# A change to a kernel

A Trainium2 kernel in raw Bass. Each change is traced through the code before it is run; then its result is given, and at the end why.

## The inputs

The reference program's inputs, by name, type and shape:

~~~text
x: float32 [128, 64, 1024]
itok_B_0_7: int32 [128]
itok_B_2182_4065: int32 [128]
itok_B_78_3631: int32 [128]
_lenS: int32 [128]
L0_cond_W_sess: float32 [8, 64, 128]
L0_cond_b_sess: float32 [8, 128]
L0_cond_W2: float32 [128, 64]
L0_cond_b2: float32 [64]
L1_cond_log_dt: float32 [64]
L1_cond_C: float32 [64, 64, 2]
L1_cond_log_A_real: float32 [64, 64]
L1_cond_A_imag: float32 [64, 64]
L1_cond_D: float32 [64]
~~~

## The kernel

This version passes the check below. Parts that the changes do not touch are left out, as marked.

~~~python
import math
from contextlib import ExitStack
import concourse.bass as bass
from concourse import mybir
ALU = mybir.AluOpType
ACT = mybir.ActivationFunctionType
AX_X = mybir.AxisListType.X
F32 = mybir.dt.float32
F16 = mybir.dt.float16
I32 = mybir.dt.int32
P = 128
SCALE = 256.0
UNSCALE = 1.0 / (SCALE * SCALE)
MAGIC = 12582912.0
TWO_PI_PARTS = (6.28125, 0.0019353071795864769)
LN2_PARTS = (0.693359375, -2.12194440054691e-04)
HALF_PI = math.pi / 2
PI_BELOW = 3.1415925
def build_cond_residual(
    nc: bass.Bass,
    x: bass.AP,
    session_ids: bass.AP,
# ... lines 23 to 35 left out
):
    B, H, T = x.shape
    S, _, HID = W_sess.shape
    N = A_imag.shape[1]
    assert B == P and HID == P and 2 * H == P and 2 * N == P
    HALF = T // 2
    PAIRS = B // 2
    NB = T // P
    TA = TB = 32
    LOW, HIGH = 4, 8
    TIMES = 2 * (LOW + HIGH)
    assert TA * TB == T and HALF == 512 and LOW * HIGH == TA == TB
    KROW = T + P
    x1_dram = nc.dram_tensor("x1_scratch", (H, B, T), F32).ap()
    k_scratch = nc.dram_tensor("k_halves", (2, H, KROW), F16)
    k_dram = k_scratch.ap()
    NX = 8
    NS = 4
    NT = 4
    AHEAD = 2
    with ExitStack() as ctx:
        def sb(name, shape, dt):
            return ctx.enter_context(nc.sbuf_tensor(name, shape, dt))
        def sem(name):
            return ctx.enter_context(nc.semaphore(name))
        psum = ctx.enter_context(nc.psum_tensor("psum", [P, 8, HALF], F32))
# ... lines 62 to 64 left out
        part_index = sb("part_index", [P, 1], F32)
        sid_i = sb("sid_i", [P, B], I32)
        cnt_i = sb("cnt_i", [P, B], I32)
        seq_i = sb("seq_i", [P, B], I32)
        len_i = sb("len_i", [P, 1], I32)
# ... lines 70 to 79 left out
        onehot = sb("onehot", [S, B], F32)
        bs_sb = sb("bs_sb", [S, HID], F32)
# ... lines 82 to 91 left out
        parT = sb("parT", [P, 4, H], F32)
        ex = sb("ex", [P, 2, H], F32)
        small = sb("small", [P, 28, H], F32)
        expo = sb("expo", [P, 4, H], F32)
        times = sb("times", [P, TIMES], F32)
        tab_im = sb("tab_im", [P, H, TIMES], F32)
# ... lines 98 to 104 left out
        is_top = sb("is_top", [P, 1], F32)
        is_bottom = sb("is_bottom", [P, 1], F32)
# ... lines 107 to 109 left out
        is_last = sb("is_last", [TA, 1], F32)
# ... lines 111 to 119 left out
        s_ids = sem("s_ids")
        s_par = sem("s_par")
        s_wraw = sem("s_wraw")
        s_small = sem("s_small")
        s_iota = sem("s_iota")
# ... lines 125 to 127 left out
        s_onehot = sem("s_onehot")
        s_biasmm = sem("s_biasmm")
# ... lines 130 to 134 left out
        s_par2 = sem("s_par2")
        s_parT = sem("s_parT")
        s_tables = sem("s_tables")
        s_coef = sem("s_coef")
        s_pool = sem("s_pool")
        s_parC = sem("s_parC")
        s_ang = sem("s_ang")
        s_trig = sem("s_trig")
        s_gmat = sem("s_gmat")
        s_kmm = sem("s_kmm")
# ... lines 145 to 170 left out
        def hid_banks(j):
            return psum[:, 2 * j:2 * j + 2, :]
        def mlp_banks(s):
            return psum[:, 4 + 2 * (s % 2):6 + 2 * (s % 2), :]
        def flat(banks):
            return banks.rearrange("p a n -> p (a n)")
        def turn_bank(q):
            return psum[:, q, :]
        def y_banks(h):
            return psum[:, 2 + 2 * (h % 2):4 + 2 * (h % 2), :].rearrange("p a n -> p (a n)")
        mask = psum[:, 6:8, :].rearrange("p a n -> p (a n)")
        small_col = {}
        def sm(name):
            if name not in small_col:
                small_col[name] = len(small_col)
            return small[:, small_col[name], :]
        kpsum = psum[0:TA, 4:8, :].rearrange("p a n -> p (a n)").rearrange("p (h b) -> p h b", b=TB)
        STEPS = PAIRS // NX
        K_STEP = 5
        POOL_TURN = 4
        POOL_PAIR = POOL_TURN * NX
        CSTEPS = H // NX
        block = ctx.enter_context(nc.Block())
        @block.sync
        def _(sp):
            for j in range(2):
                sp.dma_start(ws_raw[j * H:(j + 1) * H, :, :], W_sess.rearrange("s c d -> c s d")).then_inc(s_wraw, 16)
            def load_x(p, slot):
                sp.dma_start(xt[:, slot, :], x[bass.ds(2 * p, 2)].rearrange("b c t -> (b c) t")).then_inc(x_loaded[slot], 16)
            def store_x1(p, slot):
                for j in range(2):
                    sp.dma_start(x1_dram[:, bass.ds(2 * p + j, 1), :].rearrange("c b t -> (c b) t"),
                                 xt[j * H:(j + 1) * H, slot, :]).then_inc(x1_stored[slot], 16)
            def stage1_step(i, first, last):
                for s in range(NX):
                    p = i * NX + s
                    sp.wait_ge(x1_ready, p + 1)
                    store_x1(p, s)
                    if not (last and s > 0):
                        nxt = (s + NX - 1) % NX
                        if not (first and s == 0):
                            sp.wait_ge(x1_stored[nxt], 32 * (i + (1 if s > 0 else 0)))
                            load_x(p + NX - 1, nxt)
            def store_kernel():
                sp.wait_ge(s_zeros, 1)
                sp.wait_ge(s_ksplit, 2)
                for half, src in enumerate((k_hi, k_lo)):
                    sp.dma_start(k_dram[half, :, 0:T].rearrange("h (a b) -> a h b", b=TB), src[:]).then_inc(s_kstored, 16)
                    sp.dma_start(k_dram[half, :, T:KROW], zeros16[:]).then_inc(s_kstored, 16)
            for s in range(NX):
# ... lines 221 to 228 left out
            def load_toeplitz(h, slot):
                row = k_dram[:, bass.ds(h, 1), :]
                sp.dma_start(toep[:, slot % NT, :, :], bass.AP(k_scratch, row.offset, [[1, P], [H * KROW, 2], [1, T]])
                             ).then_inc(t_loaded[slot % NT], 16)
            def load_channel(h, slot):
                sp.dma_start(xt[:, slot, :], x1_dram[bass.ds(h, 1)].rearrange("a b t -> (a b) t")).then_inc(c_loaded[slot], 16)
            def store_out(h, slot):
                sp.dma_start(out[:, bass.ds(h, 1), :].rearrange("b a t -> (b a) t"), xt[:, slot, :]).then_inc(out_stored[slot], 16)
            def stage2_step(i, first, last):
                for s in range(NX):
                    h = i * NX + s
                    sp.wait_ge(out_ready, h + 1)
                    store_out(h, s)
                    if not (last and s > 0) and not (first and s == 0):
                        nxt = (s + NX - 1) % NX
                        sp.wait_ge(out_stored[nxt], 16 * (i + (1 if s > 0 else 0)))
                        load_channel(h + NX - 1, nxt)
                    if not (last and s + NT >= NX):
                        load_toeplitz(h + NT, s)
# ... lines 248 to 261 left out
        def _(pool):
            nc.gpsimd.iota(iota_t[:], pattern=[[1, T]], base=0, channel_multiplier=0,
                           allow_small_or_imprecise_dtypes=True).then_inc(s_iota, 1)
            at = 0
            for unit in (1, TB):
                for step_, n in ((unit, LOW), (unit * LOW, HIGH)):
                    nc.gpsimd.iota(times[:, at:at + n], pattern=[[-step_, n]], base=step_ * (n - 1), channel_multiplier=0,
                                   allow_small_or_imprecise_dtypes=True).then_inc(s_iota, 1)
                    at += n
            nc.gpsimd.iota(part_index[:], pattern=[[0, 1]], base=0, channel_multiplier=1,
                           allow_small_or_imprecise_dtypes=True).then_inc(s_iota, 1)
            nc.gpsimd.memset(ident[:], 0.0).then_inc(s_ident0, 1)
            pool.wait_ge(s_ident0, 1)
            nc.gpsimd.affine_select(out=ident[:], in_=ident[:], compare_op=ALU.not_equal, fill=1.0, base=0,
                                    pattern=[[-1, P]], channel_multiplier=1).then_inc(s_ident, 1)
            done = [0]
            def link(ins):
                done[0] += 1
                ins.then_inc(s_pool, 1)
                pool.wait_ge(s_pool, done[0])
            mul = lambda o, a, b: nc.gpsimd.tensor_tensor(o, a, b, ALU.mult)
            add = lambda o, a, b: nc.gpsimd.tensor_tensor(o, a, b, ALU.add)
            line = lambda o, a, m, c: nc.gpsimd.tensor_scalar(o, a, m, c, ALU.mult, ALU.add)
            def over_times(v):
                return (v.unsqueeze(2).to_broadcast([P, H, TIMES]), times[:].unsqueeze(1).to_broadcast([P, H, TIMES]))
            pool.wait_ge(s_ang, 1)
            mul(tab_re[:], *over_times(sm("re")))
            link(mul(tab_im[:], *over_times(sm("im"))))
            link(line(tab_k[:], tab_im[:], 1.0 / (2.0 * math.pi), MAGIC))
# ... lines 291 to 293 left out
            link(add(tab_im[:], tab_im[:], tab_k[:]))
            nc.gpsimd.tensor_scalar(tab_im[:], tab_im[:], PI_BELOW, -PI_BELOW, ALU.min, ALU.max).then_inc(s_tables, 1)
            pool.wait_ge(s_trig, 6)
            link(mul(tab_c[:], tab_c[:], tab_c[:]))
            mul(tab_im[:], tab_im[:], tab_re[:])
            link(line(tab_c[:], tab_c[:], -2.0, 1.0))
            link(mul(tab_c[:], tab_c[:], tab_re[:]))
            b_low, b_high, a_low, a_high = (slice(0, LOW), slice(LOW, LOW + HIGH), slice(LOW + HIGH, 2 * LOW + HIGH),
                                            slice(2 * LOW + HIGH, TIMES))
            scaled = lambda o, a, m: nc.gpsimd.tensor_scalar(o, a, m, 1.0, ALU.mult, ALU.mult)
            u, v, w, z = (low[:, k] for k in range(4))
            def over_high(dst, high):
                shape = [P, H, HIGH, LOW]
                spread_low = lambda t: t.unsqueeze(2).to_broadcast(shape)
                spread_high = lambda t: t[:, :, high].unsqueeze(3).to_broadcast(shape)
                split = lambda t: t.rearrange("p h (x y) -> p h x y", y=LOW)
                mul(split(dst), spread_low(u), spread_high(tab_c))
                link(mul(split(outer[:]), spread_low(v), spread_high(tab_im)))
                return add(dst, dst, outer[:])
            scaled(u, tab_c[:, :, b_low], is_top[:, 0:1])
            scaled(w, tab_im[:, :, b_low], is_bottom[:, 0:1])
            scaled(v, tab_c[:, :, b_low], is_bottom[:, 0:1])
            link(scaled(z, tab_im[:, :, b_low], is_top[:, 0:1]))
            add(u, u, w)
            link(nc.gpsimd.tensor_tensor(v, v, z, ALU.subtract))
            link(over_high(emat[:], b_high))
            pool.wait_ge(s_coef, 1)
            per_mode = lambda t: sm(t).unsqueeze(2).to_broadcast([P, H, LOW])
            mul(u, tab_c[:, :, a_low], per_mode("gp"))
            mul(w, tab_im[:, :, a_low], per_mode("gq"))
            mul(v, tab_c[:, :, a_low], per_mode("gq"))
            link(mul(z, tab_im[:, :, a_low], per_mode("gp")))
            add(u, u, w)
            link(nc.gpsimd.tensor_tensor(v, v, z, ALU.subtract))
            over_high(gmat[:], a_high).then_inc(s_gmat, 1)
            pool.wait_ge(s_gmat, 1)
            def copy_scales(i):
                nc.gpsimd.tensor_copy(scale_now[:], channel_scale[:, bass.ds(i * NX, NX)]).then_inc(scale_copied, 1)
            def split_hi(i, s):
                p = i * NX + s
                pool.wait_ge(x_loaded[s], 16 * (i + 1))
                pool.wait_ge(h_ready, 2 * (p - NS) + 2)
                if s == 0:
                    pool.wait_ge(scale_copied, i - POOL_TURN + 1)
                pool.sem_inc(pool_passed, 1)
                nc.gpsimd.tensor_scalar(xs[H:P, s % NS, 1, :], xt[H:P, s, :], scale_now[H:P, s:s + 1], 1.0,
                                        ALU.mult, ALU.mult).then_inc(hi_by_pool, 1)
            def step(i, first):
                if not first:
                    pool.wait_ge(hi_by_pool, NX * i - POOL_PAIR)
                copy_scales(i)
                for s in range(NX):
                    split_hi(i, s)
            step(POOL_TURN, True)
            with pool.Fori(POOL_TURN + 1, STEPS) as i:
                step(i, False)
        @block.scalar
        def _(act):
            for ap, src in ((par[:, 0:N], log_A_real), (par[:, N:2 * N], A_imag),
                            (par[:, 2 * N:4 * N], C.rearrange("h n z -> h (n z)")), (ex[:, 0, :], log_dt.partition_broadcast(P))):
                act.dma_start(ap, src).then_inc(s_par, 16)
            for ap, src in ((sid_i, session_ids), (cnt_i, channel_counts), (seq_i, seq_lens)):
                act.dma_start(ap[:], src.partition_broadcast(P)).then_inc(s_ids, 16)
            act.dma_start(len_i[:], conv_lens.rearrange("(b a) -> b a", a=1)).then_inc(s_ids, 16)
            act.dma_start(bs_sb[:], b_sess).then_inc(s_small, 16)
            act.dma_start(w2_sb[:], W2).then_inc(s_small, 16)
            for j in range(2):
                act.dma_start(b2_col[j * H:(j + 1) * H, :], b2.rearrange("(s a) -> s a", a=1)).then_inc(s_small, 16)
            act.dma_start(d_all[:], D.partition_broadcast(TA)).then_inc(s_small, 16)
            def split_hi(i, s, j, first):
                p = i * NX + s
                q = slice(j * H, (j + 1) * H)
                act.wait_ge(x_loaded[s], 16 * (i + 1))
                if not (first and s < NS):
                    act.wait_ge(h_ready, 2 * (p - NS) + 2)
                act.sem_inc(act_passed, 1)
                nc.scalar.activation(xs[q, s % NS, j, :], xt[q, s, :], ACT.Copy,
                                     scale=channel_scale[q, bass.ds(p, 1)]).then_inc(hi_by_act[j], 1)
            def step(i, first, last):
                for s in range(NX):
                    p = i * NX + s
                    for j in range(2):
                        act.wait_ge(h_ready, 2 * p + j + 1)
                        if j == 0 and not (first and s < 2):
                            act.wait_ge(o_ready, p - 1)
                        act.sem_inc(act_passed, 1)
                        nc.scalar.activation(hid[:, s % 2, j, :], flat(hid_banks(j)), ACT.Gelu,
                                             bias=bias_all[:, bass.ds(2 * p + j, 1)],
                                             scale=UNSCALE).then_inc(gelu_done, 1)
                        over, slot = divmod(s + AHEAD + 1, NX)
                        static = isinstance(i, int)
                        if not (last and over) and (j == 0 or static and p + AHEAD + 1 < POOL_PAIR):
                            split_hi(i + over, slot, j, first and not over)
            act.wait_ge(s_scale, 1)
            for s in range(AHEAD + 1):
                for j in range(2):
                    split_hi(0, s, j, True)
            act.wait_ge(s_bias, 1)
            step(0, True, False)
            step(1, False, False)
            act.wait_ge(s_ang, 1)
            nc.scalar.activation(sm("t_step"), sm("t_step_arg"), ACT.Tanh).then_inc(s_trig, 1)
            act.wait_ge(s_tables, 1)
            nc.scalar.activation(tab_re[:], tab_re[:], ACT.Exp).then_inc(s_trig, 1)
            nc.scalar.activation(sm("sin_half"), sm("half_arg"), ACT.Sin).then_inc(s_trig, 1)
            nc.scalar.activation(sm("cos_half"), sm("half_arg_c"), ACT.Sin).then_inc(s_trig, 1)
            nc.scalar.activation(tab_c[:], tab_im[:], ACT.Sin, scale=0.5).then_inc(s_trig, 1)
            nc.scalar.activation(tab_im[:], tab_im[:], ACT.Sin).then_inc(s_trig, 1)
            for i in range(2, POOL_TURN):
                step(i, False, False)
            with act.Fori(POOL_TURN, STEPS - 1) as i:
                step(i, False, False)
            step(STEPS - 1, False, True)
            def split_hi(i, s, first):
                h = i * NX + s
                for q in range(2):
                    act.wait_ge(turned, 2 * h + q + 1)
                    if q == 0 and not (first and s < 2):
                        act.wait_ge(conv_done, h - 1)
                    nc.scalar.activation(u_hi[:, s % 2, q * (NB // 2):(q + 1) * (NB // 2), :].rearrange("p k b -> p (k b)"),
                                         turn_bank(q), ACT.Copy, scale=SCALE).then_inc(u_hi_done, 1)
            def unscale(h, s, first):
                act.wait_ge(conv_done, h + 1)
                if not (first and s < 2):
                    act.wait_ge(out_ready, h - 1)
                y = y_banks(s)
                nc.scalar.activation(ys[:, s % 2, :], bass.AP(y.tensor, y.offset + T - 1, [y.ap[0], [-1, T]]), ACT.Copy, scale=UNSCALE).then_inc(y_scaled, 1)
            def step2(i, first, last):
                for s in range(NX):
                    if s < NX - 1:
                        split_hi(i, s + 1, first)
                    elif not last:
                        split_hi(i + 1, 0, False)
                    unscale(i * NX + s, s, first)
# ... lines 428 to 433 left out
        def _(dve):
            chain = [0]
            def link(ins):
                chain[0] += 1
                ins.then_inc(s_chain, 1)
                dve.wait_ge(s_chain, chain[0])
            V = nc.vector
            V.memset(zeros16[:], 0.0).then_inc(s_zeros, 1)
            dve.wait_ge(s_par, 64)
            c_parts = par[:, 2 * N:4 * N].rearrange("h (n z) -> h n z", z=2)
            for k, v in enumerate((par[:, 0:N], par[:, N:2 * N], c_parts[:, :, 0], c_parts[:, :, 1])):
                ins = V.tensor_copy(par2[:, k], v.unsqueeze(1).to_broadcast([H, 2, N]))
            ins.then_inc(s_par2, 1)
            dve.wait_ge(s_ids, 64)
            dve.wait_ge(s_iota, 6)
            V.tensor_copy(chan_of_part[0:H, :], part_index[0:H, :])
            V.tensor_scalar(chan_of_part[H:P, :], part_index[H:P, :], float(-H), None, ALU.add)
            V.tensor_copy(sid_f[:], sid_i[:])
# ... lines 452 to 458 left out
            link(V.tensor_copy(seq_min_i[:], seq_min[:, 0:1]))
            V.tensor_scalar(onehot[:], sid_f[0:S, :], part_index[0:S, 0:1], None, ALU.is_equal).then_inc(s_onehot, 1)
            V.tensor_scalar(w_offset_f[:], sid_f[0:1, :], float(S - 1), 0.0, ALU.min, ALU.max)
            link(V.tensor_scalar(live[:], cnt_f[:], chan_of_part[:, 0:1], SCALE, ALU.is_gt, ALU.mult))
            V.tensor_scalar(w_offset[:], w_offset_f[:], 2.0 * HID, None, ALU.mult).then_inc(s_offset, 1)
            for j in range(2):
                q = slice(j * H, (j + 1) * H)
                ins = V.tensor_copy(channel_scale[q, :], live[q, :].rearrange("p (n j) -> p n j", j=2)[:, :, j])
            ins.then_inc(s_scale, 1)
            dve.wait_ge(s_wraw, 32)
            link(V.tensor_scalar(w_tab[:, :, 0, :], ws_raw[:], SCALE, None, ALU.mult))
            V.scalar_tensor_tensor(out=w_tab[:, :, 1, :], in0=ws_raw[:], scalar=SCALE, in1=w_tab[:, :, 0, :],
                                   op0=ALU.mult, op1=ALU.subtract).then_inc(s_wsplit, 1)
            dve.wait_ge(s_biasmm, 1)
            V.tensor_copy(bias_all[:], psum[:, 7, 0:B]).then_inc(s_bias, 1)
            V.tensor_scalar(is_bottom[:], part_index[:], float(N), None, ALU.is_ge)
            V.tensor_scalar(is_top[:], part_index[:], float(N), None, ALU.is_lt)
            V.tensor_scalar(is_last[:], part_index[0:TA, :], float(TA - 1), None, ALU.is_equal)
            dve.wait_ge(s_parT, 1)
            V.tensor_copy(parT[:], psum[:, 6, 0:4 * H].rearrange("p (k h) -> p k h", k=4)).then_inc(s_parC, 1)
            dve.wait_ge(s_parC, 1)
            dve.wait_ge(s_par, 64)
            link(V.tensor_copy(ex[:, 1, :], parT[:, 0, :]))
            v = ex[:]
            k = expo[:, 0:2, :]
            acc = expo[:, 2:4, :]
            link(V.tensor_scalar(k, v, 1.0 / math.log(2.0), MAGIC, ALU.mult, ALU.add))
            link(V.tensor_scalar(k, k, -MAGIC, None, ALU.add))
            for part in LN2_PARTS:
                link(V.scalar_tensor_tensor(out=v, in0=k, scalar=-part, in1=v, op0=ALU.mult, op1=ALU.add))
            link(V.tensor_scalar(acc, v, 1.0 / math.factorial(7), 1.0 / math.factorial(6), ALU.mult, ALU.add))
            for n in range(5, -1, -1):
                link(V.tensor_tensor(acc, acc, v, ALU.mult))
                link(V.tensor_scalar(acc, acc, 1.0 / math.factorial(n), None, ALU.add))
            link(V.tensor_scalar(v.bitcast(I32), k, 127.0, float(1 << 23), ALU.add, ALU.mult))
            link(V.tensor_tensor(ex[:], acc, v, ALU.mult))
            dt, rate = ex[:, 0, :], ex[:, 1, :]
            a_im, c_re, c_im = parT[:, 1, :], parT[:, 2, :], parT[:, 3, :]
            V.tensor_tensor(sm("im"), a_im, dt, ALU.mult)
            V.tensor_scalar(sm("a_re"), rate, -1.0, None, ALU.mult)
            link(V.tensor_tensor(sm("re0"), rate, dt, ALU.mult))
            link(V.tensor_scalar(sm("re"), sm("re0"), -1.0, None, ALU.mult))
            def reduce_angle(ang, k):
                link(V.tensor_scalar(k, ang, 1.0 / (2.0 * math.pi), MAGIC, ALU.mult, ALU.add))
                link(V.tensor_scalar(k, k, -MAGIC, None, ALU.add))
                for part in TWO_PI_PARTS:
                    link(V.scalar_tensor_tensor(out=ang, in0=k, scalar=-part, in1=ang, op0=ALU.mult, op1=ALU.add))
                link(V.tensor_scalar(ang, ang, PI_BELOW, -PI_BELOW, ALU.min, ALU.max))
            def cosine_argument(dst, ang):
                link(V.scalar_tensor_tensor(out=dst, in0=ang, scalar=-1.0, in1=ang, op0=ALU.mult, op1=ALU.min))
                return V.tensor_scalar(dst, dst, HALF_PI, None, ALU.add)
            link(V.tensor_copy(sm("step"), sm("im")))
            reduce_angle(sm("step"), sm("k1"))
            link(V.tensor_scalar(sm("half_arg"), sm("step"), 0.5, None, ALU.mult))
            link(cosine_argument(sm("half_arg_c"), sm("half_arg")))
            V.tensor_scalar(sm("t_step_arg"), sm("re"), 0.5, None, ALU.mult).then_inc(s_ang, 1)
            def coefficients():
                dve.wait_ge(s_trig, 4)
                V.tensor_scalar(sm("one_minus_t"), sm("t_step"), -1.0, 1.0, ALU.mult, ALU.add)
                V.tensor_tensor(sm("sin2"), sm("sin_half"), sm("sin_half"), ALU.mult)
                V.tensor_tensor(sm("sincos"), sm("sin_half"), sm("cos_half"), ALU.mult)
                V.tensor_tensor(sm("abs2"), sm("a_re"), sm("a_re"), ALU.mult)
                link(V.tensor_tensor(sm("aim2"), a_im, a_im, ALU.mult))
                V.reciprocal(sm("k1"), sm("one_minus_t"))
                link(V.tensor_tensor(sm("abs2"), sm("abs2"), sm("aim2"), ALU.add))
                V.tensor_tensor(sm("em1"), sm("k1"), sm("t_step"), ALU.mult)
                V.tensor_scalar(sm("aim2"), sm("sin2"), -2.0, 1.0, ALU.mult, ALU.add)
                link(V.reciprocal(sm("inv"), sm("abs2")))
                V.tensor_scalar(sm("k1"), sm("em1"), 2.0, 1.0, ALU.mult, ALU.add)
                link(V.tensor_tensor(sm("er"), sm("em1"), sm("aim2"), ALU.mult))
                V.tensor_tensor(sm("er"), sm("er"), sm("sin2"), ALU.subtract)
                link(V.tensor_tensor(sm("ei"), sm("k1"), sm("sincos"), ALU.mult))
                V.tensor_tensor(sm("zr"), sm("er"), sm("a_re"), ALU.mult)
                V.tensor_tensor(sm("k1"), sm("ei"), a_im, ALU.mult)
                V.tensor_tensor(sm("zi"), sm("ei"), sm("a_re"), ALU.mult)
                link(V.tensor_tensor(sm("sin2"), sm("er"), a_im, ALU.mult))
                V.tensor_tensor(sm("zr"), sm("zr"), sm("k1"), ALU.add)
                V.tensor_tensor(sm("zi"), sm("zi"), sm("sin2"), ALU.subtract)
                link(V.tensor_scalar(sm("inv"), sm("inv"), 4.0, None, ALU.mult))
                V.tensor_tensor(sm("zr"), sm("zr"), sm("inv"), ALU.mult)
                link(V.tensor_tensor(sm("zi"), sm("zi"), sm("inv"), ALU.mult))
                V.tensor_tensor(sm("k1"), c_re, sm("zr"), ALU.mult)
                V.tensor_tensor(sm("er"), c_im, sm("zi"), ALU.mult)
                V.tensor_tensor(sm("ei"), c_re, sm("zi"), ALU.mult)
                link(V.tensor_tensor(sm("sin2"), c_im, sm("zr"), ALU.mult))
                V.tensor_tensor(sm("er"), sm("k1"), sm("er"), ALU.subtract)
                link(V.tensor_tensor(sm("ei"), sm("ei"), sm("sin2"), ALU.add))
                V.tensor_scalar(sm("k1"), sm("er"), is_top[:, 0:1], None, ALU.mult)
                V.tensor_scalar(sm("aim2"), sm("ei"), is_top[:, 0:1], -1.0, ALU.mult, ALU.mult)
                V.tensor_scalar(sm("gp"), sm("ei"), is_bottom[:, 0:1], -1.0, ALU.mult, ALU.mult)
                link(V.tensor_scalar(sm("gq"), sm("er"), is_bottom[:, 0:1], -1.0, ALU.mult, ALU.mult))
                V.tensor_tensor(sm("gp"), sm("gp"), sm("k1"), ALU.add)
                V.tensor_tensor(sm("gq"), sm("gq"), sm("aim2"), ALU.add).then_inc(s_coef, 1)
            def split_kernel():
                dve.wait_ge(s_small, 80)
                link(V.tensor_scalar(d_last[:], d_all[:], 1.0, is_last[:, 0:1], ALU.add, ALU.mult))
                dve.wait_ge(s_kmm, 1)
                link(V.tensor_tensor(kpsum[:, :, TB - 1], kpsum[:, :, TB - 1], d_last[:], ALU.add))
                V.tensor_scalar(k_hi[:], kpsum, SCALE, None, ALU.mult).then_inc(s_ksplit, 1)
                dve.wait_ge(s_ksplit, 1)
                V.scalar_tensor_tensor(out=k_lo[:].rearrange("p h b -> p (h b)"), in0=kpsum.rearrange("p h b -> p (h b)"),
                                       scalar=SCALE, in1=k_hi[:].rearrange("p h b -> p (h b)"),
                                       op0=ALU.mult, op1=ALU.subtract).then_inc(s_ksplit, 1)
            def split_lo(i, s, by_pool):
                p = i * NX + s
                for j in range(2):
                    q = slice(j * H, (j + 1) * H)
                    other = slice((1 - j) * H, (2 - j) * H)
                    if j == 1 and by_pool:
                        dve.wait_ge(hi_by_pool, p - POOL_PAIR + 1)
                    else:
                        dve.wait_ge(hi_by_act[j], p + 1)
                    V.scalar_tensor_tensor(out=xs[other, s % NS, j, :], in0=xt[q, s, :],
                                           scalar=channel_scale[q, bass.ds(p, 1)],
                                           in1=xs[q, s % NS, j, :], op0=ALU.mult, op1=ALU.subtract).then_inc(x_split, 1)
            def add_mlp(i, s, masked):
                p = i * NX + s
                dve.wait_ge(o_ready, p + 1)
                if not masked:
                    V.scalar_tensor_tensor(out=xt[:, s, :], in0=flat(mlp_banks(s)), scalar=b2_col[:, 0:1],
                                           in1=xt[:, s, :], op0=ALU.add, op1=ALU.add).then_inc(x1_ready, 1)
                    return
                V.tensor_scalar(tmp[:], flat(mlp_banks(s)), b2_col[:, 0:1], None, ALU.add).then_inc(tmp_done, 1)
                dve.wait_ge(tmp_done, 2 * p + 1)
                V.scalar_tensor_tensor(out=tmp[:], in0=iota_t[:], scalar=seq_pair[:, bass.ds(p, 1)],
                                       in1=tmp[:], op0=ALU.is_lt, op1=ALU.mult).then_inc(tmp_done, 1)
                dve.wait_ge(tmp_done, 2 * p + 2)
                V.tensor_tensor(xt[:, s, :], xt[:, s, :], tmp[:], ALU.add).then_inc(x1_ready, 1)
            def step(i, last, masked):
                for s in range(NX):
                    over, slot = divmod(s + AHEAD, NX)
                    if not (last and over):
                        split_lo(i + over, slot, not isinstance(i, int) or i + over >= POOL_TURN)
                    add_mlp(i, s, masked)
            def stage1(masked):
                for s in range(AHEAD):
                    split_lo(0, s, False)
                for i in range(3):
                    step(i, False, masked)
                coefficients()
                for i in range(3, K_STEP):
                    step(i, False, masked)
                split_kernel()
                with dve.Fori(K_STEP, STEPS - 1) as i:
                    step(i, False, masked)
                step(STEPS - 1, True, masked)
# ... lines 605 to 609 left out
            with dve.Else():
                stage1(False)
            dve.wait_ge(x1_ready, PAIRS)
            V.tensor_scalar(mask, iota_t[:], len_f[:, 0:1], None, ALU.is_lt).then_inc(mask_ready, 1)
            dve.wait_ge(mask_ready, 1)
            def split_u(i, s):
                h = i * NX + s
                for q in range(2):
                    blocks = slice(q * (NB // 2), (q + 1) * (NB // 2))
                    dve.wait_ge(u_hi_done, 2 * h + q + 1)
                    V.scalar_tensor_tensor(out=u_lo[:, s % 2, blocks, :].rearrange("p k b -> p (k b)"),
                                           in0=turn_bank(q), scalar=SCALE,
                                           in1=u_hi[:, s % 2, blocks, :].rearrange("p k b -> p (k b)"),
                                           op0=ALU.mult, op1=ALU.subtract).then_inc(u_split, 1)
            def finish(h, s):
                dve.wait_ge(y_scaled, h + 1)
                dve.sem_inc(dve_passed, 1)
                V.copy_predicated(xt[:, s, :], mask.bitcast(I32), ys[:, s % 2, :]).then_inc(out_ready, 1)
            def step2(i, last):
                for s in range(NX):
                    if s < NX - 1:
                        split_u(i, s + 1)
                    elif not last:
                        split_u(i + 1, 0)
                    finish(i * NX + s, s)
# ... lines 635 to 638 left out
        @block.tensor
        def _(pe):
            M = nc.tensor.matmul
            pe.wait_ge(s_small, 80)
            pe.wait_ge(s_onehot, 1)
            M(psum[:, 7, 0:B], bs_sb[:], onehot[:], start=True, stop=True).then_inc(s_biasmm, 1)
            pe.wait_ge(s_par2, 1)
            pe.wait_ge(s_ident, 1)
            for k in range(4):
                ins = nc.tensor.transpose(psum[:, 6, k * H:(k + 1) * H], par2[:, k].rearrange("h a n -> h (a n)"),
                                          ident[0:H, 0:H])
            ins.then_inc(s_parT, 1)
            w_flat = w_tab[:].rearrange("p s h d -> p (s h d)")
            def offsets(i):
                _, values = nc.values_load_multi_w_load_instructions(
                    w_offset[0:1, bass.ds(i * 2 * NX, 2 * NX)], engines=[mybir.EngineType.PE],
                    min_val=0, max_val=(S - 1) * 2 * HID,
                    skip_runtime_bounds_check_because="w_offset is clamped to the table where it is made")
                return values
            def hidden(i, s, j, first, at):
                p = i * NX + s
                pe.wait_ge(x_split, 2 * p + j + 1)
                if not (first and s == 0):
                    pe.wait_ge(gelu_done, 2 * (p - 1) + j + 1)
                for bank in range(2):
                    cols = slice(bank * HALF, (bank + 1) * HALF)
                    for half in range(2):
                        ins = M(hid_banks(j)[:, bank, :], w_flat[:, bass.ds(at[2 * s + j] + half * HID, HID)],
                                xs[:, s % NS, j, cols], start=(half == 0), stop=(half == 1))
                ins.then_inc(h_ready, 1)
            def output(p, s, first):
                pe.wait_ge(gelu_done, 2 * p + 2)
                if not first:
                    pe.wait_ge(x1_ready, p - 1)
                for bank in range(2):
                    for j in range(2):
                        ins = M(mlp_banks(s)[j * H:(j + 1) * H, bank, :], w2_sb[:],
                                hid[:, s % 2, j, bank * HALF:(bank + 1) * HALF], start=True, stop=True)
                ins.then_inc(o_ready, 1)
            def step(i, first, behind_kernel):
                at = offsets(i)
                for s in range(NX):
                    for j in range(2):
                        hidden(i, s, j, first, at)
                    if s == 1 and behind_kernel:
                        pe.wait_ge(s_ksplit, 2)
                    if not (s == 0 and (first or behind_kernel)):
                        output(i * NX + s - 1, (s - 1) % NX, first and s < 3)
            pe.wait_ge(s_offset, 1)
            pe.wait_ge(s_wsplit, 1)
            step(0, True, False)
            with pe.Fori(1, K_STEP) as i:
# ... lines 691 to 701 left out
            def turn(i, s, first):
                h = i * NX + s
                pe.wait_ge(c_loaded[s], 16 * (i + 1))
                for q in range(2):
                    if not (first and s == 0):
                        pe.wait_ge(u_split, 2 * (h - 1) + q + 1)
                    for b in range(NB // 2):
                        k = q * (NB // 2) + b
                        ins = nc.tensor.transpose(turn_bank(q)[:, b * P:(b + 1) * P], xt[:, s, k * P:(k + 1) * P], ident[:])
                    ins.then_inc(turned, 1)
# ... lines 712 to 728 left out
            def step2(i, first, last):
                for s in range(NX):
                    if s < NX - 1:
                        turn(i, s + 1, first)
                    elif not last:
                        turn(i + 1, 0, False)
                    conv(i, s, first)
# ... lines 736 to 742 left out
_INS = ['x', 'itok_B_0_7', 'itok_B_2182_4065', 'itok_B_78_3631', '_lenS', 'L0_cond_W_sess', 'L0_cond_b_sess',
        'L0_cond_W2', 'L0_cond_b2', 'L1_cond_log_dt', 'L1_cond_C', 'L1_cond_log_A_real', 'L1_cond_A_imag', 'L1_cond_D']
_OUTS = [((128, 64, 1024), 'float32')]
def kernel(**inputs):
# ... lines 747 to 752 left out
    for name in _INS:
        a = _np.ascontiguousarray(inputs[name])
        arrays[f"in_{name}_dram"] = a
        args.append(nc.dram_tensor(f"in_{name}_dram", a.shape, _mybir.dt.from_np(a.dtype), kind="ExternalInput").ap())
    for i, (shape, dtype) in enumerate(_OUTS):
        dt = _mybir.dt.from_np(_np.dtype(dtype))
        args.append(nc.dram_tensor(f"out_{i}_dram", shape, dt, kind="ExternalOutput").ap())
# ... lines 760 to 764 left out
~~~

## The check

Each version is built for the chip and then run in the instruction-level simulator with its race detector on. The run must end, and the outputs must be finite and agree with the reference within bounds. A version can fail by a data race, a semaphore race, a deadlock, NaN or inf, wrong values, a read of memory that it has not written, or a refusal by the build. The simulator fills memory that was never written with NaN and refuses most reads of bytes that still belong to an earlier tile.

## Change 1, to the kernel above

~~~diff
--- before.py
+++ after.py
@@ -14,7 +14,6 @@
 MAGIC = 12582912.0
 TWO_PI_PARTS = (6.28125, 0.0019353071795864769)
 LN2_PARTS = (0.693359375, -2.12194440054691e-04)
-HALF_PI = math.pi / 2
 PI_BELOW = 3.1415925
 def build_cond_residual(
     nc: bass.Bass,
@@ -135,10 +134,11 @@
         s_par2 = sem("s_par2")
         s_parT = sem("s_parT")
         s_tables = sem("s_tables")
-        s_coef = sem("s_coef")
+        s_abs2 = sem("s_abs2")
+        s_re = sem("s_re")
+        s_inv = sem("s_inv")
         s_pool = sem("s_pool")
         s_parC = sem("s_parC")
-        s_ang = sem("s_ang")
         s_trig = sem("s_trig")
         s_gmat = sem("s_gmat")
         s_kmm = sem("s_kmm")
@@ -187,6 +187,7 @@
         kpsum = psum[0:TA, 4:8, :].rearrange("p a n -> p (a n)").rearrange("p (h b) -> p h b", b=TB)
         STEPS = PAIRS // NX
         K_STEP = 5
+        RECIPROCAL_STEP = 2
         POOL_TURN = 4
         POOL_PAIR = POOL_TURN * NX
         CSTEPS = H // NX
@@ -281,10 +282,38 @@
                 pool.wait_ge(s_pool, done[0])
             mul = lambda o, a, b: nc.gpsimd.tensor_tensor(o, a, b, ALU.mult)
             add = lambda o, a, b: nc.gpsimd.tensor_tensor(o, a, b, ALU.add)
+            sub = lambda o, a, b: nc.gpsimd.tensor_tensor(o, a, b, ALU.subtract)
             line = lambda o, a, m, c: nc.gpsimd.tensor_scalar(o, a, m, c, ALU.mult, ALU.add)
+            shifted = lambda o, a, c, m: nc.gpsimd.tensor_scalar(o, a, c, m, ALU.add, ALU.mult)
+            scaled = lambda o, a, m: nc.gpsimd.tensor_scalar(o, a, m, 1.0, ALU.mult, ALU.mult)
+            pool.wait_ge(s_parC, 1)
+            pool.wait_ge(s_par, 64)
+            link(scaled(ex[:, 1, :], parT[:, 0, :], 1.0))
+            v = ex[:]
+            k = expo[:, 0:2, :]
+            acc = expo[:, 2:4, :]
+            link(line(k, v, 1.0 / math.log(2.0), MAGIC))
+            link(shifted(k, k, -MAGIC, 1.0))
+            for part in LN2_PARTS:
+                link(scaled(acc, k, -part))
+                link(add(v, v, acc))
+            link(line(acc, v, 1.0 / math.factorial(7), 1.0 / math.factorial(6)))
+            for n in range(5, -1, -1):
+                link(mul(acc, acc, v))
+                link(shifted(acc, acc, 1.0 / math.factorial(n), 1.0))
+            link(shifted(v.bitcast(I32), k, 127.0, float(1 << 23)))
+            link(mul(ex[:], acc, v))
+            dt, rate = ex[:, 0, :], ex[:, 1, :]
+            a_im, c_re, c_im = parT[:, 1, :], parT[:, 2, :], parT[:, 3, :]
+            mul(sm("im"), a_im, dt)
+            scaled(sm("a_re"), rate, -1.0)
+            mul(sm("aim2"), a_im, a_im)
+            link(mul(sm("abs2"), rate, rate))
+            add(sm("abs2"), sm("abs2"), sm("aim2")).then_inc(s_abs2, 1)
+            mul(sm("re"), sm("a_re"), dt).then_inc(s_re, 1)
+            pool.wait_ge(s_re, 1)
             def over_times(v):
                 return (v.unsqueeze(2).to_broadcast([P, H, TIMES]), times[:].unsqueeze(1).to_broadcast([P, H, TIMES]))
-            pool.wait_ge(s_ang, 1)
             mul(tab_re[:], *over_times(sm("re")))
             link(mul(tab_im[:], *over_times(sm("im"))))
             link(line(tab_k[:], tab_im[:], 1.0 / (2.0 * math.pi), MAGIC))
@@ -300,7 +329,6 @@
             link(mul(tab_c[:], tab_c[:], tab_re[:]))
             b_low, b_high, a_low, a_high = (slice(0, LOW), slice(LOW, LOW + HIGH), slice(LOW + HIGH, 2 * LOW + HIGH),
                                             slice(2 * LOW + HIGH, TIMES))
-            scaled = lambda o, a, m: nc.gpsimd.tensor_scalar(o, a, m, 1.0, ALU.mult, ALU.mult)
             u, v, w, z = (low[:, k] for k in range(4))
             def over_high(dst, high):
                 shape = [P, H, HIGH, LOW]
@@ -315,16 +343,46 @@
             scaled(v, tab_c[:, :, b_low], is_bottom[:, 0:1])
             link(scaled(z, tab_im[:, :, b_low], is_top[:, 0:1]))
             add(u, u, w)
-            link(nc.gpsimd.tensor_tensor(v, v, z, ALU.subtract))
+            link(sub(v, v, z))
             link(over_high(emat[:], b_high))
-            pool.wait_ge(s_coef, 1)
+            pool.wait_ge(s_inv, 1)
+            mul(sm("em1"), sm("inv_t"), sm("t_step"))
+            link(mul(sm("sin2"), sm("sin_half"), sm("sin_half")))
+            line(sm("cos"), sm("sin2"), -2.0, 1.0)
+            link(line(sm("exp"), sm("em1"), 2.0, 1.0))
+            mul(sm("er"), sm("em1"), sm("cos"))
+            link(mul(sm("ei"), sm("exp"), sm("sin")))
+            sub(sm("er"), sm("er"), sm("sin2"))
+            link(scaled(sm("ei"), sm("ei"), 0.5))
+            scaled(sm("inv"), sm("inv"), 4.0)
+            mul(sm("zr"), sm("er"), sm("a_re"))
+            mul(sm("zr2"), sm("ei"), a_im)
+            mul(sm("zi"), sm("ei"), sm("a_re"))
+            link(mul(sm("zi2"), sm("er"), a_im))
+            add(sm("zr"), sm("zr"), sm("zr2"))
+            link(sub(sm("zi"), sm("zi"), sm("zi2")))
+            mul(sm("zr"), sm("zr"), sm("inv"))
+            link(mul(sm("zi"), sm("zi"), sm("inv")))
+            mul(sm("er"), c_re, sm("zr"))
+            mul(sm("zr2"), c_im, sm("zi"))
+            mul(sm("ei"), c_re, sm("zi"))
+            link(mul(sm("zi2"), c_im, sm("zr")))
+            sub(sm("er"), sm("er"), sm("zr2"))
+            link(add(sm("ei"), sm("ei"), sm("zi2")))
+            negated = lambda o, a, m: nc.gpsimd.tensor_scalar(o, a, m, -1.0, ALU.mult, ALU.mult)
+            scaled(sm("p_top"), sm("er"), is_top[:, 0:1])
+            negated(sm("q_top"), sm("ei"), is_top[:, 0:1])
+            negated(sm("gp"), sm("ei"), is_bottom[:, 0:1])
+            link(negated(sm("gq"), sm("er"), is_bottom[:, 0:1]))
+            add(sm("gp"), sm("gp"), sm("p_top"))
+            link(add(sm("gq"), sm("gq"), sm("q_top")))
             per_mode = lambda t: sm(t).unsqueeze(2).to_broadcast([P, H, LOW])
             mul(u, tab_c[:, :, a_low], per_mode("gp"))
             mul(w, tab_im[:, :, a_low], per_mode("gq"))
             mul(v, tab_c[:, :, a_low], per_mode("gq"))
             link(mul(z, tab_im[:, :, a_low], per_mode("gp")))
             add(u, u, w)
-            link(nc.gpsimd.tensor_tensor(v, v, z, ALU.subtract))
+            link(sub(v, v, z))
             over_high(gmat[:], a_high).then_inc(s_gmat, 1)
             pool.wait_ge(s_gmat, 1)
             def copy_scales(i):
@@ -349,12 +407,12 @@
                 step(i, False)
         @block.scalar
         def _(act):
+            for ap, src in ((sid_i, session_ids), (cnt_i, channel_counts), (seq_i, seq_lens)):
+                act.dma_start(ap[:], src.partition_broadcast(P)).then_inc(s_ids, 16)
+            act.dma_start(len_i[:], conv_lens.rearrange("(b a) -> b a", a=1)).then_inc(s_ids, 16)
             for ap, src in ((par[:, 0:N], log_A_real), (par[:, N:2 * N], A_imag),
                             (par[:, 2 * N:4 * N], C.rearrange("h n z -> h (n z)")), (ex[:, 0, :], log_dt.partition_broadcast(P))):
                 act.dma_start(ap, src).then_inc(s_par, 16)
-            for ap, src in ((sid_i, session_ids), (cnt_i, channel_counts), (seq_i, seq_lens)):
-                act.dma_start(ap[:], src.partition_broadcast(P)).then_inc(s_ids, 16)
-            act.dma_start(len_i[:], conv_lens.rearrange("(b a) -> b a", a=1)).then_inc(s_ids, 16)
             act.dma_start(bs_sb[:], b_sess).then_inc(s_small, 16)
             act.dma_start(w2_sb[:], W2).then_inc(s_small, 16)
             for j in range(2):
@@ -391,12 +449,13 @@
             act.wait_ge(s_bias, 1)
             step(0, True, False)
             step(1, False, False)
-            act.wait_ge(s_ang, 1)
-            nc.scalar.activation(sm("t_step"), sm("t_step_arg"), ACT.Tanh).then_inc(s_trig, 1)
+            act.wait_ge(s_re, 1)
+            nc.scalar.activation(sm("t_step"), sm("re"), ACT.Tanh, scale=0.5).then_inc(s_trig, 1)
             act.wait_ge(s_tables, 1)
             nc.scalar.activation(tab_re[:], tab_re[:], ACT.Exp).then_inc(s_trig, 1)
-            nc.scalar.activation(sm("sin_half"), sm("half_arg"), ACT.Sin).then_inc(s_trig, 1)
-            nc.scalar.activation(sm("cos_half"), sm("half_arg_c"), ACT.Sin).then_inc(s_trig, 1)
+            one = LOW - 2
+            nc.scalar.activation(sm("sin_half"), tab_im[:, :, one], ACT.Sin, scale=0.5).then_inc(s_trig, 1)
+            nc.scalar.activation(sm("sin"), tab_im[:, :, one], ACT.Sin).then_inc(s_trig, 1)
             nc.scalar.activation(tab_c[:], tab_im[:], ACT.Sin, scale=0.5).then_inc(s_trig, 1)
             nc.scalar.activation(tab_im[:], tab_im[:], ACT.Sin).then_inc(s_trig, 1)
             for i in range(2, POOL_TURN):
@@ -444,8 +503,13 @@
             for k, v in enumerate((par[:, 0:N], par[:, N:2 * N], c_parts[:, :, 0], c_parts[:, :, 1])):
                 ins = V.tensor_copy(par2[:, k], v.unsqueeze(1).to_broadcast([H, 2, N]))
             ins.then_inc(s_par2, 1)
+            dve.wait_ge(s_iota, 6)
+            V.tensor_scalar(is_bottom[:], part_index[:], float(N), None, ALU.is_ge)
+            V.tensor_scalar(is_top[:], part_index[:], float(N), None, ALU.is_lt)
+            V.tensor_scalar(is_last[:], part_index[0:TA, :], float(TA - 1), None, ALU.is_equal)
+            dve.wait_ge(s_parT, 1)
+            V.tensor_copy(parT[:], psum[:, 6, 0:4 * H].rearrange("p (k h) -> p k h", k=4)).then_inc(s_parC, 1)
             dve.wait_ge(s_ids, 64)
-            dve.wait_ge(s_iota, 6)
             V.tensor_copy(chan_of_part[0:H, :], part_index[0:H, :])
             V.tensor_scalar(chan_of_part[H:P, :], part_index[H:P, :], float(-H), None, ALU.add)
             V.tensor_copy(sid_f[:], sid_i[:])
@@ -471,84 +535,12 @@
                                    op0=ALU.mult, op1=ALU.subtract).then_inc(s_wsplit, 1)
             dve.wait_ge(s_biasmm, 1)
             V.tensor_copy(bias_all[:], psum[:, 7, 0:B]).then_inc(s_bias, 1)
-            V.tensor_scalar(is_bottom[:], part_index[:], float(N), None, ALU.is_ge)
-            V.tensor_scalar(is_top[:], part_index[:], float(N), None, ALU.is_lt)
-            V.tensor_scalar(is_last[:], part_index[0:TA, :], float(TA - 1), None, ALU.is_equal)
-            dve.wait_ge(s_parT, 1)
-            V.tensor_copy(parT[:], psum[:, 6, 0:4 * H].rearrange("p (k h) -> p k h", k=4)).then_inc(s_parC, 1)
-            dve.wait_ge(s_parC, 1)
-            dve.wait_ge(s_par, 64)
-            link(V.tensor_copy(ex[:, 1, :], parT[:, 0, :]))
-            v = ex[:]
-            k = expo[:, 0:2, :]
-            acc = expo[:, 2:4, :]
-            link(V.tensor_scalar(k, v, 1.0 / math.log(2.0), MAGIC, ALU.mult, ALU.add))
-            link(V.tensor_scalar(k, k, -MAGIC, None, ALU.add))
-            for part in LN2_PARTS:
-                link(V.scalar_tensor_tensor(out=v, in0=k, scalar=-part, in1=v, op0=ALU.mult, op1=ALU.add))
-            link(V.tensor_scalar(acc, v, 1.0 / math.factorial(7), 1.0 / math.factorial(6), ALU.mult, ALU.add))
-            for n in range(5, -1, -1):
-                link(V.tensor_tensor(acc, acc, v, ALU.mult))
-                link(V.tensor_scalar(acc, acc, 1.0 / math.factorial(n), None, ALU.add))
-            link(V.tensor_scalar(v.bitcast(I32), k, 127.0, float(1 << 23), ALU.add, ALU.mult))
-            link(V.tensor_tensor(ex[:], acc, v, ALU.mult))
-            dt, rate = ex[:, 0, :], ex[:, 1, :]
-            a_im, c_re, c_im = parT[:, 1, :], parT[:, 2, :], parT[:, 3, :]
-            V.tensor_tensor(sm("im"), a_im, dt, ALU.mult)
-            V.tensor_scalar(sm("a_re"), rate, -1.0, None, ALU.mult)
-            link(V.tensor_tensor(sm("re0"), rate, dt, ALU.mult))
-            link(V.tensor_scalar(sm("re"), sm("re0"), -1.0, None, ALU.mult))
-            def reduce_angle(ang, k):
-                link(V.tensor_scalar(k, ang, 1.0 / (2.0 * math.pi), MAGIC, ALU.mult, ALU.add))
-                link(V.tensor_scalar(k, k, -MAGIC, None, ALU.add))
-                for part in TWO_PI_PARTS:
-                    link(V.scalar_tensor_tensor(out=ang, in0=k, scalar=-part, in1=ang, op0=ALU.mult, op1=ALU.add))
-                link(V.tensor_scalar(ang, ang, PI_BELOW, -PI_BELOW, ALU.min, ALU.max))
-            def cosine_argument(dst, ang):
-                link(V.scalar_tensor_tensor(out=dst, in0=ang, scalar=-1.0, in1=ang, op0=ALU.mult, op1=ALU.min))
-                return V.tensor_scalar(dst, dst, HALF_PI, None, ALU.add)
-            link(V.tensor_copy(sm("step"), sm("im")))
-            reduce_angle(sm("step"), sm("k1"))
-            link(V.tensor_scalar(sm("half_arg"), sm("step"), 0.5, None, ALU.mult))
-            link(cosine_argument(sm("half_arg_c"), sm("half_arg")))
-            V.tensor_scalar(sm("t_step_arg"), sm("re"), 0.5, None, ALU.mult).then_inc(s_ang, 1)
-            def coefficients():
-                dve.wait_ge(s_trig, 4)
-                V.tensor_scalar(sm("one_minus_t"), sm("t_step"), -1.0, 1.0, ALU.mult, ALU.add)
-                V.tensor_tensor(sm("sin2"), sm("sin_half"), sm("sin_half"), ALU.mult)
-                V.tensor_tensor(sm("sincos"), sm("sin_half"), sm("cos_half"), ALU.mult)
-                V.tensor_tensor(sm("abs2"), sm("a_re"), sm("a_re"), ALU.mult)
-                link(V.tensor_tensor(sm("aim2"), a_im, a_im, ALU.mult))
-                V.reciprocal(sm("k1"), sm("one_minus_t"))
-                link(V.tensor_tensor(sm("abs2"), sm("abs2"), sm("aim2"), ALU.add))
-                V.tensor_tensor(sm("em1"), sm("k1"), sm("t_step"), ALU.mult)
-                V.tensor_scalar(sm("aim2"), sm("sin2"), -2.0, 1.0, ALU.mult, ALU.add)
-                link(V.reciprocal(sm("inv"), sm("abs2")))
-                V.tensor_scalar(sm("k1"), sm("em1"), 2.0, 1.0, ALU.mult, ALU.add)
-                link(V.tensor_tensor(sm("er"), sm("em1"), sm("aim2"), ALU.mult))
-                V.tensor_tensor(sm("er"), sm("er"), sm("sin2"), ALU.subtract)
-                link(V.tensor_tensor(sm("ei"), sm("k1"), sm("sincos"), ALU.mult))
-                V.tensor_tensor(sm("zr"), sm("er"), sm("a_re"), ALU.mult)
-                V.tensor_tensor(sm("k1"), sm("ei"), a_im, ALU.mult)
-                V.tensor_tensor(sm("zi"), sm("ei"), sm("a_re"), ALU.mult)
-                link(V.tensor_tensor(sm("sin2"), sm("er"), a_im, ALU.mult))
-                V.tensor_tensor(sm("zr"), sm("zr"), sm("k1"), ALU.add)
-                V.tensor_tensor(sm("zi"), sm("zi"), sm("sin2"), ALU.subtract)
-                link(V.tensor_scalar(sm("inv"), sm("inv"), 4.0, None, ALU.mult))
-                V.tensor_tensor(sm("zr"), sm("zr"), sm("inv"), ALU.mult)
-                link(V.tensor_tensor(sm("zi"), sm("zi"), sm("inv"), ALU.mult))
-                V.tensor_tensor(sm("k1"), c_re, sm("zr"), ALU.mult)
-                V.tensor_tensor(sm("er"), c_im, sm("zi"), ALU.mult)
-                V.tensor_tensor(sm("ei"), c_re, sm("zi"), ALU.mult)
-                link(V.tensor_tensor(sm("sin2"), c_im, sm("zr"), ALU.mult))
-                V.tensor_tensor(sm("er"), sm("k1"), sm("er"), ALU.subtract)
-                link(V.tensor_tensor(sm("ei"), sm("ei"), sm("sin2"), ALU.add))
-                V.tensor_scalar(sm("k1"), sm("er"), is_top[:, 0:1], None, ALU.mult)
-                V.tensor_scalar(sm("aim2"), sm("ei"), is_top[:, 0:1], -1.0, ALU.mult, ALU.mult)
-                V.tensor_scalar(sm("gp"), sm("ei"), is_bottom[:, 0:1], -1.0, ALU.mult, ALU.mult)
-                link(V.tensor_scalar(sm("gq"), sm("er"), is_bottom[:, 0:1], -1.0, ALU.mult, ALU.mult))
-                V.tensor_tensor(sm("gp"), sm("gp"), sm("k1"), ALU.add)
-                V.tensor_tensor(sm("gq"), sm("gq"), sm("aim2"), ALU.add).then_inc(s_coef, 1)
+            def reciprocals():
+                dve.wait_ge(s_abs2, 1)
+                dve.wait_ge(s_trig, 1)
+                link(V.tensor_scalar(sm("one_minus_t"), sm("t_step"), -1.0, 1.0, ALU.mult, ALU.add))
+                V.reciprocal(sm("inv"), sm("abs2"))
+                V.reciprocal(sm("inv_t"), sm("one_minus_t")).then_inc(s_inv, 1)
             def split_kernel():
                 dve.wait_ge(s_small, 80)
                 link(V.tensor_scalar(d_last[:], d_all[:], 1.0, is_last[:, 0:1], ALU.add, ALU.mult))
@@ -593,10 +585,10 @@
             def stage1(masked):
                 for s in range(AHEAD):
                     split_lo(0, s, False)
-                for i in range(3):
+                for i in range(RECIPROCAL_STEP):
                     step(i, False, masked)
-                coefficients()
-                for i in range(3, K_STEP):
+                reciprocals()
+                for i in range(RECIPROCAL_STEP, K_STEP):
                     step(i, False, masked)
                 split_kernel()
                 with dve.Fori(K_STEP, STEPS - 1) as i:
~~~

### Trace

1. The hunks in order.
   - `HALF_PI` goes.
   - Semaphores: `s_coef` and `s_ang` go; `s_abs2`, `s_re` and `s_inv` come.
   - `RECIPROCAL_STEP = 2` is new.
   - Pool: the exponential over `ex`, `expo` and `parT` moves here from the Vector engine, with `sm("im")`, `a_re`, `aim2`, `abs2` and `re`. The `s_ang` wait goes.
   - Pool: `scaled` is defined earlier.
   - Pool: the `s_coef` wait becomes `s_inv`, and the coefficient arithmetic follows it.
   - Scalar: the `s_ids` DMAs are issued before the `s_par` DMAs. Tanh waits on `s_re` and reads `re`. `sin_half` and `sin` read column `one` of `tab_im`.
   - Vector: `is_bottom`, `is_top`, `is_last`, the wait on `s_parT` and the `parT` copy out of bank 6 move ahead of the `s_ids` wait.
   - Vector: the old exponential, angle and coefficient code goes, and `reciprocals()` comes.
   - `stage1` calls `reciprocals()` after step 1 instead of `coefficients()` after step 2.
   - No hunk touches the tensor block.

2. Semaphore declarations. `s_abs2`, `s_re` and `s_inv` each get one increment, on the Pool `add`, the Pool `mul` into `re`, and the Vector `reciprocal` into `inv_t`. The removed `s_ang` had two waiters, Pool and Scalar; Pool's is dropped and Scalar's becomes `s_re`. The removed `s_coef` had one, which becomes `s_inv`. No printed wait is left on a vanished name.

3. Pool exponential, inputs. It reads `parT[:, 0, :]` after `pool.wait_ge(s_parC, 1)` and `ex[:, 0, :]` after `pool.wait_ge(s_par, 64)`. Four DMAs times 16 is 64, so the full count means all of them landed, even with their issue moved. All operands are in SBUF; `parT` is the SBUF copy, so Pool touches no PSUM.

4. Pool exponential, arithmetic. Each dependent pair has a `link`. `scaled(acc, k, -part)` then `add(v, v, acc)` replaces the fused form. `k` is a small whole number and the first LN2 part has few bits, so that product is exact. `shifted(v.bitcast(I32), k, 127.0, 2^23)` gives (k+127)·2^23, exact in fp32, and `acc` was finished before `v` is overwritten. The values hold.

5. Do `im`, `a_re` and `aim2` lack a wait of their own? `link(mul(sm("abs2"), rate, rate))` follows them on Pool. Each core takes its instructions in order, and completion needs all eight cores (the Trainium skill, GPSIMD Engine Reference), so that wait covers the three earlier ones. `re` reads `a_re` after it, and `pool.wait_ge(s_re, 1)` comes before `mul(tab_re...)`.

6. Scalar. `times` for unit 1 with LOW = 4 starts with base 3 and step -1: 3, 2, 1, 0. Column `one` = 2 is time 1, so `tab_im[:, :, 2]` is the reduced angle of `im`. The reads come after `act.wait_ge(s_tables, 1)`. The increments of `s_trig` are Tanh, Exp, two Sin, `tab_c` and `tab_im`: six, as Pool's wait on 6 asks. The Vector wait on 1 is met by Tanh alone, since that queue is strict FIFO.

7. Coefficients. `cos` = 1 - 2·sin2, `exp` = 1 + 2·em1, er = em1·cos - sin2, ei = exp·sin/2. The old `sincos` is sin/2, so the two agree. The signs of `p_top`, `q_top`, `gp` and `gq` match the old `k1`, `aim2`, `gp` and `gq`. `inv` is written before `inv_t` on the same engine, whose increment Pool awaits. Distinct `sm` names: im, a_re, aim2, abs2, re, t_step, sin_half, sin, one_minus_t, inv, inv_t, em1, sin2, cos, exp, er, ei, zr, zr2, zi, zi2, p_top, q_top, gp, gq: 25, within the 28 columns of `small`.

8. Vector prologue. The new order on this queue is: `zeros16` memset, `dve.wait_ge(s_par, 64)`, four `par2` copies with `s_par2` to 1, `dve.wait_ge(s_iota, 6)`, three masks, `dve.wait_ge(s_parT, 1)`, `parT` copy. Only then come `dve.wait_ge(s_ids, 64)` and, further down, `V.tensor_scalar(onehot[:], ...).then_inc(s_onehot, 1)`. `s_iota` reaches 6 from one `iota_t`, four `times` and one `part_index`, with nothing awaited before them in the Pool block. So the queue gets as far as the `s_parT` wait. Who raises `s_parT`?

9. The tensor block raises it, with `ins.then_inc(s_parT, 1)` after four transposes into bank 6. Its printed order is:
   - `pe.wait_ge(s_small, 80)`, five DMAs on the Scalar queue, which arrives.
   - `pe.wait_ge(s_onehot, 1)`.
   - `M(psum[:, 7, 0:B], bs_sb[:], onehot[:], ...)` with `s_biasmm`.
   - `pe.wait_ge(s_par2, 1)`, `pe.wait_ge(s_ident, 1)`, the transposes, `s_parT`.

   Tensor therefore stops at `s_onehot` = 0 until Vector writes `onehot`. Vector stops at `s_parT` = 0 until Tensor has transposed. Can another increment of either break this? The printed lines show one increment of each: `s_onehot` on Vector after the wait, `s_parT` on Tensor after the wait. These blocks print contiguously from the start of the tensor block to `s_parT`, and on Vector from the masks to the `parT` copy. Could Tensor pull a transpose forward? The Trainium skill (TensorE: Matmul & The Clock Gate) allows only weight loads to be pulled ahead, with matmuls in program order, and a wait in the instruction stream is not jumped for work behind it.

10. Comparison with the old order. There `onehot` was computed, then `dve.wait_ge(s_biasmm, 1)`, then `dve.wait_ge(s_parT, 1)`. Tensor could take its steps in turn. The move turned that chain into a cycle of two engines.

11. Consequences. `s_parC` stays 0, so Pool waits at the head of its exponential. `s_scale` stays 0, so Scalar waits before its first `split_hi`. Sync waits for `x1_ready`. The stop comes before any output is written, on every schedule and for all data.

12. Weighing. The moved arithmetic, counts and names hold as far as printed; lines 291-293, 452-458 and other left-out spans do not bear on the cycle. The cycle `s_parT` needs `s_onehot` needs `s_parT` is certain and is met in the prologue, ahead of anything that could give a wrong value. The forecast is a deadlock.

Verdict before the run: it deadlocks (chance of passing: 2 in 100).

### Result

The version deadlocked.

~~~text
DeadlockException: Deadlock detected!
simulate(): machine quiescent with 21 timeline(s) still parked — deadlock:
  core 0 I-2122: parked on SemWait { wait: SyncWait { sync_type: semaphore, id: 116, ant_name: Some("s_parT"), wait_mode: sem_ge_imm, wait_value: Some(1), wait_reg: None }, receive_overhead_ns: 7 }
  core 0 I-3604: parked on SemWait { wait: SyncWait { sync_type: semaphore, id: 108, ant_name: Some("s_onehot"), wait_mode: sem_ge_imm, wait_value: Some(1), wait_reg: None }, receive_overhead_ns: 29 }
[cut]
~~~

## Trying a fix

Step 9 found this. In the message, I-2122 is Vector waiting for s_parT at 1 and I-3604 is Tensor waiting for s_onehot at 1; the rest is cut. Tensor must transpose before that wait, which keeps the early parT copy that feeds Pool.

~~~diff
--- before.py
+++ after.py
@@ -632,7 +632,4 @@
         def _(pe):
             M = nc.tensor.matmul
-            pe.wait_ge(s_small, 80)
-            pe.wait_ge(s_onehot, 1)
-            M(psum[:, 7, 0:B], bs_sb[:], onehot[:], start=True, stop=True).then_inc(s_biasmm, 1)
             pe.wait_ge(s_par2, 1)
             pe.wait_ge(s_ident, 1)
@@ -641,4 +638,7 @@
                                           ident[0:H, 0:H])
             ins.then_inc(s_parT, 1)
+            pe.wait_ge(s_small, 80)
+            pe.wait_ge(s_onehot, 1)
+            M(psum[:, 7, 0:B], bs_sb[:], onehot[:], start=True, stop=True).then_inc(s_biasmm, 1)
             w_flat = w_tab[:].rearrange("p s h d -> p (s h d)")
             def offsets(i):
~~~

The transposes need only s_par2, raised before Vector waits for s_parT, and s_ident, raised before Pool waits for s_parC, so the cycle is gone. Banks 6 and 7 stay separate, and no count changes. The remaining risk is a fault in the moved Pool arithmetic or in reciprocals() that the early stop hid; the printed waits there appear complete, so a pass is likely. Chance of passing: 88 in 100.

The patched version failed with a data race.

~~~text
RaceCondition: Single-core race (core 0)
WRITE(tab_im) without proper synchronization with prior op READ(tab_im) which is Activation instruction #87, but this WRITE is only synchronized with Activation instructions through #78.
Prior Instruction I-1240 : ACT Activation out=[dt.float32@small_set+896:[[1792, 128], [1, 64]]] in=[dt.float32@tab_im_set+2:[[1536, 128], [24, 64]], 0, 1, 0] func=ActivationFunctionType.Sin  update:S[s_trig]++1
Current Instruction I-1242 : ACT Activation out=[dt.float32@tab_im_set:[[1536, 128], [1, 1536]]] in=[dt.float32@tab_im_set:[[1536, 128], [1, 1536]], 0, 1, 0] func=ActivationFunctionType.Sin  update:S[s_trig]++1
~~~

### A second try, on top of the first

The first deadlock is gone, and a race that it hid now shows. Prior I-1240, Activation #87, writes sm("sin") and reads tab_im at +2 with step 24: the added column one = LOW - 2 = 2 with TIMES = 24. Current I-1242 is the Sin that overwrites all 1536 elements of tab_im. Scalar waits for s_tables and not for its own later activations, so that write is synchronized only through #78. The sin_half read has the same layout and the same gap. The old code read half_arg and half_arg_c there. The repair must order both column reads before the overwrite. Tanh, Exp and these two Sins raise s_trig to 4, so a wait for 4 before the tab_c Sin covers them and leaves both later increments behind the wait.

~~~diff
--- before.py
+++ after.py
@@ -457,4 +457,5 @@
             nc.scalar.activation(sm("sin_half"), tab_im[:, :, one], ACT.Sin, scale=0.5).then_inc(s_trig, 1)
             nc.scalar.activation(sm("sin"), tab_im[:, :, one], ACT.Sin).then_inc(s_trig, 1)
+            act.wait_ge(s_trig, 4)
             nc.scalar.activation(tab_c[:], tab_im[:], ACT.Sin, scale=0.5).then_inc(s_trig, 1)
             nc.scalar.activation(tab_im[:], tab_im[:], ACT.Sin).then_inc(s_trig, 1)
~~~

All four counted increments precede the wait on Scalar, so it ends, and both column reads are complete before tab_im is overwritten. The tab_c Sin still reads tab_im unwaited, but with the full pattern that the in-place Sin uses, as in the passing kernel. Pool's wait for 6 and Vector's for 1 keep their counts. Rewritten Pool operations could still hide a race or wrong value, though their dependent pairs are linked. Chance of passing: 86 in 100.

The patched version passed the check.

The pass, not checked on a chip, shows the values within bounds and both faults gone. The run of the first try had already shown the reorder ending the deadlock; the wait was never tried without it. The patch cures both faults but adds more order than needed: the `tab_c` Sin now waits for the column reads too, though it does not write `tab_im`. The same wait directly before the in-place Sin would leave the `tab_c` Sin free of it. Nothing of the change is given up.

## Why change 1 failed

The deciding rule for the deadlock comes from the code: a queue does not pass its own unmet wait. In the kernel before the change, Vector wrote `onehot` first and waited for `s_biasmm` and then `s_parT`, the order in which Tensor supplies them. The Trainium skill on TensorE lets only weight loads be pulled ahead, with matmuls in program order, so a chip would hang as well.

The race has its own rule: the check does not take queue order on Scalar as proof that a read of one column is over before a later activation overwrites the whole tensor. Before the change no Scalar activation read part of `tab_im`; the two small Sins read other columns of `small`, which nothing overwrote there. The runs do not show whether a chip would return wrong values from this race. No chip run was made.

The trace in hindsight. The forecast was right. Step 8 brought Vector to the `s_parT` wait with `onehot` unwritten, and step 9 closed the cycle through Tensor's `s_onehot` wait.

A second fault lay behind it. Step 6 checked that the column reads of `tab_im` follow `s_tables` and counted six `s_trig` increments, both of which hold. It did not ask what orders those reads before the last Sin, which writes `tab_im` in place. Step 12 weighed the counts and names as holding, and this gap was in neither.

The recounts agree: five `s_small` DMAs give 80, and there are 25 `sm` names. The exponential of step 4 and the coefficients of step 7 could not be judged from the failing version; the patched version ran them and its outputs agreed with the reference. Step 12 set lines 452-458 aside; they lie behind the stopped wait, so the verdict did not rest on them.

To carry over. When a change moves a wait earlier on one engine's queue, list the increments it now precedes. Then follow the engine that supplies the awaited semaphore through every wait before that increment, even when its block is not in the diff. When a change adds a read of part of a tensor, find the next write of that tensor and what orders it after the read, on the same engine too.
